# A change to a kernel

A Trainium2 kernel in raw Bass. Each change is traced through the code before it is run; then its result is given, and at the end why.

## The inputs

From the reference program:

~~~python
kernel_name = 'mk_dlrm_tower_d1_rec_r8_5e0371'
~~~

The reference program's inputs, by name, type and shape:

~~~text
r_dense_features: float32 [512, 128]
ids: int32 [512, 26]
tbl_0: float32 [1000, 128]
tbl_1: float32 [125000, 128]
tbl_2: float32 [1250, 128]
tbl_3: float32 [1250, 128]
tbl_4: float32 [12500, 128]
tbl_5: float32 [1250, 128]
tbl_6: float32 [12500, 128]
tbl_7: float32 [1250, 128]
tbl_8: float32 [12500, 128]
tbl_9: float32 [12500, 128]
tbl_10: float32 [1000, 128]
tbl_11: float32 [1000, 128]
tbl_12: float32 [1250, 128]
tbl_13: float32 [12500, 128]
tbl_14: float32 [1250, 128]
tbl_15: float32 [12500, 128]
tbl_16: float32 [1000, 128]
tbl_17: float32 [1250, 128]
tbl_18: float32 [1000, 128]
tbl_19: float32 [12500, 128]
tbl_20: float32 [12500, 128]
tbl_21: float32 [1250, 128]
tbl_22: float32 [1250, 128]
tbl_23: float32 [1000, 128]
tbl_24: float32 [1250, 128]
tbl_25: float32 [1000, 128]
W_top1: float32 [607, 512]
b_top1: float32 [512]
W_top2: float32 [512, 256]
b_top2: float32 [256]
W_top3: float32 [256, 1]
~~~

## The kernel

This version passes the check below.

~~~python
from contextlib import ExitStack
import concourse.bass as bass
from concourse import mybir
F32 = mybir.dt.float32
F32R = mybir.dt.float32r
I32 = mybir.dt.int32
U32 = mybir.dt.uint32
ALU = mybir.AluOpType
ACT = mybir.ActivationFunctionType
P = 128
N_TABLES = 26
N_FEATURES = N_TABLES + 1
PAD = 32
QUARTERS = 4
JQ = P // QUARTERS
GATHER_GROUP = 4
ONE_HOT_TABLES = [0, 10, 11, 16, 18, 23]
GATHERED_TABLES = [n for n in range(N_TABLES) if n not in ONE_HOT_TABLES]
N_ONE_HOT = len(ONE_HOT_TABLES)
N_GATHERED = len(GATHERED_TABLES)
SLOTS = [0] + [n + 1 for n in ONE_HOT_TABLES] + [n + 1 for n in GATHERED_TABLES]
LANES = 4
BLOCKS = -(-N_FEATURES // LANES)
BLOCK_ROWS = [min(LANES * c + LANES - 1, N_FEATURES - 1) for c in range(BLOCKS)]
BLOCK_AT = [sum(BLOCK_ROWS[:c]) for c in range(BLOCKS)]
PAIR_ROWS = sum(BLOCK_ROWS)
def dlrm_tower(nc, dense, ids_gather, ids_one_hot, tables, w_dense, w_pairs, b1, w2, b2, w3, out):
    batch = dense.shape[0]
    tiles = batch // P
    rows = tables[ONE_HOT_TABLES[0]].shape[0]
    KR = 125
    chunks = rows // KR
    hidden1 = w_dense.shape[2]
    hidden2 = w2.shape[1]
    n1, n2 = hidden1 // P, hidden2 // P
    assert all(tables[n].shape[0] == rows for n in ONE_HOT_TABLES) and rows == KR * chunks
    moved = 1 + N_GATHERED
    groups = [range(a, min(a + GATHER_GROUP, moved)) for a in range(0, moved, GATHER_GROUP)]
    NG = len(groups)
    SPAN = 2 * P
    units = [(n, h) for h in range(batch // SPAN) for n in range(N_ONE_HOT)]
    OH_RING = 4
    FIRST_JOBS = [("look", 0), ("move", 0), ("look", 1), ("look", 2), ("move", 1), ("look", 3), ("move", 2),
                  ("look", 4), ("move", 3), ("look", 5), ("look", 6), ("move", 4), ("move", 5)]
    FIRST_TILE_JOBS = [[("look", 7)], [("move", 0)], [("move", 1)], [("look", 8)],
                       [("look", 9), ("move", 2), ("move", 3), ("look", 10), ("move", 4), ("look", 11), ("move", 5)]]
    TILE_JOBS = [[], [("move", 0)], [("move", 1)], [], [("move", 2), ("move", 3), ("move", 4), ("move", 5)]]
    N_FIRST = len(FIRST_JOBS)
    LAST_LOOK = FIRST_JOBS.index(("look", N_ONE_HOT - 1)) + 1
    N_TILE = sum(map(len, TILE_JOBS))
    ROUNDS = (N_FIRST + sum(map(len, FIRST_TILE_JOBS))) // 2
    assert N_FIRST + sum(map(len, FIRST_TILE_JOBS)) == 2 * ROUNDS and N_TILE % 2 == 0
    def numbered(rounds, jobs, at):
        return [(2 * rounds + at + i, rounds + (at + i) // 2, (at + i) % 2, kind, what)
                for i, (kind, what) in enumerate(jobs)]
    def emptied_before(t, bank):
        if isinstance(t, int) and t == 0:
            return (N_FIRST + 1 - bank) // 2
        return N_TILE // 2 * t + ROUNDS - N_TILE // 2
    def jobs_at(t, point):
        if isinstance(t, int) and t == 0:
            return numbered(0, FIRST_TILE_JOBS[point], N_FIRST + sum(map(len, FIRST_TILE_JOBS[:point])))
        return numbered(emptied_before(t, 0), TILE_JOBS[point], sum(map(len, TILE_JOBS[:point])))
    first_jobs = numbered(0, FIRST_JOBS, 0)
    def move_job(t, g):
        jobs = first_jobs if t == 0 else [j for point in range(5) for j in jobs_at(t - 1, point)]
        return next(k for k, _, _, kind, what in jobs if (kind, what) == ("move", g))
    def look_job(u):
        jobs = first_jobs + [j for point in range(5) for j in jobs_at(0, point)]
        return next(k for k, _, _, kind, what in jobs if (kind, what) == ("look", u))
    HALF = JQ // 2
    def slot(m):
        return 0 if m == 0 else N_ONE_HOT + m
    with ExitStack() as ctx:
        def sb(name, shape, dt=F32):
            return ctx.enter_context(nc.sbuf_tensor(name, shape, dt))
        def psum(name, shape):
            return ctx.enter_context(nc.psum_tensor(name, shape, F32))
        def sem(name):
            return ctx.enter_context(nc.semaphore(name))
        ident = sb("ident", [P, P])
        row_id = sb("row_id", [KR, chunks])
        idx = sb("idx", [P, tiles, N_GATHERED], I32)
        ids_all = sb("ids_all", [KR, N_ONE_HOT, batch], I32)
        table = sb("table", [KR, N_ONE_HOT, chunks, P])
        table_hi = [sb(f"table_hi{n}", [KR, chunks, P], F32R) for n in range(N_ONE_HOT)]
        table_lo = [sb(f"table_lo{n}", [KR, chunks, P], F32R) for n in range(N_ONE_HOT)]
        one_hot = [sb(f"one_hot{i}", [KR, chunks, SPAN], F32R) for i in range(OH_RING)]
        looked_up = sb("looked_up", [P, N_ONE_HOT, batch])
        e = sb("e", [P, moved, P])
        eT = sb("eT", [P, P, PAD])
        gram = sb("gram", [P, LANES * BLOCKS, JQ])
        pairs_t = sb("pairs_t", [P, QUARTERS, PAIR_ROWS])
        pairs = sb("pairs", [PAIR_ROWS, LANES, P])
        wd = sb("wd", [P, 2, hidden1])
        wd_sum = sb("wd_sum", [P, hidden1])
        wp = sb("wp", [PAIR_ROWS, LANES, hidden1])
        w2s = sb("w2s", [P, n1, hidden2])
        w3s = sb("w3s", [P, n2])
        b1s = sb("b1s", [P, n1])
        b2s = sb("b2s", [P, n2])
        h1 = sb("h1", [P, n1, P])
        h2 = sb("h2", [P, n2, P])
        y = sb("y", [1, batch])
        ps_x = [psum(f"ps_x{i}", [P, GATHER_GROUP, P]) for i in range(2)]
        ps_g = [psum(f"ps_g{i}", [P, 512]) for i in range(2)]
        ps_t = [psum(f"ps_t{i}", [P, 4, P]) for i in range(2)]
        ps_h = [psum(f"ps_h{i}", [P, n1 // 2, P]) for i in range(2)]
        ps_z = [ps_g[i][:, 0:2 * P].rearrange("p (q s) -> p q s", q=2) for i in range(2)]
        ps_h2 = [ps_t[i][:, 0, :] for i in range(n2)]
        ps_y = ps_g[1][0:1, 0:P]
        s_idx = sem("s_idx")
        s_ids_all = [sem(f"s_ids_all{i}") for i in range(N_ONE_HOT)]
        s_table = [sem(f"s_table{i}") for i in range(N_ONE_HOT)]
        s_dense = sem("s_dense")
        s_wd = sem("s_wd")
        s_w = sem("s_w")
        s_wd_sum = sem("s_wd_sum")
        s_eT_read = sem("s_eT_read")
        s_gathered = [sem(f"s_gathered{i}") for i in range(NG)]
        s_const = sem("s_const")
        s_hi = sem("s_hi")
        s_lo = sem("s_lo")
        s_one_hot = sem("s_one_hot")
        s_zero = sem("s_zero")
        s_x = sem("s_x")
        s_emptied = [sem(f"s_emptied{i}") for i in range(2)]
        s_slots = sem("s_slots")
        s_gram = sem("s_gram")
        s_gram_act = sem("s_gram_act")
        s_gram_dve = sem("s_gram_dve")
        s_turn = sem("s_turn")
        s_turn_act = sem("s_turn_act")
        s_turn_dve = sem("s_turn_dve")
        s_pairs = sem("s_pairs")
        s_pairs_act = sem("s_pairs_act")
        s_pairs_dve = sem("s_pairs_dve")
        s_h1 = sem("s_h1")
        s_h1_act = sem("s_h1_act")
        s_h1_dve = sem("s_h1_dve")
        s_h2 = sem("s_h2")
        s_h2_act = sem("s_h2_act")
        s_h2_dve = sem("s_h2_dve")
        s_y = sem("s_y")
        s_y_row = sem("s_y_row")
        s_out = sem("s_out")
        def copies(kind, what, bank):
            if kind == "look":
                n, h = units[what]
                return [(looked_up[:, n, h * SPAN:(h + 1) * SPAN], bank[:, 0:2, :].rearrange("p a s -> p (a s)"))]
            group = groups[what]
            parts = [(0, 0, 1), (slot(1), 1, len(group))] if what == 0 else [(slot(group[0]), 0, len(group))]
            return [(eT[:, :, at:at + b - a].rearrange("p s f -> p f s"), bank[:, a:b, :]) for at, a, b in parts]
        block = ctx.enter_context(nc.Block())
        @block.sync
        def _(sp):
            for i, n in enumerate(ONE_HOT_TABLES):
                if i >= 2:
                    sp.wait_ge(s_lo, i - 1)
                sp.dma_start(ids_all[:, i, :], ids_one_hot[i].partition_broadcast(KR)).then_inc(s_ids_all[i], 16)
                sp.dma_start(table[:, i], tables[n].rearrange("(p c) d -> p c d", c=chunks)).then_inc(s_table[i], 16)
            sp.wait_ge(s_lo, N_ONE_HOT - 1)
            sp.dma_start(wd[:], w_dense.rearrange("s p n -> p s n")).then_inc(s_wd, 16)
            sp.wait_ge(s_lo, N_ONE_HOT)
            sp.dma_start(wp[:], w_pairs.rearrange("a p n -> p a n")).then_inc(s_w, 16)
            sp.dma_start(w2s[:], w2.rearrange("(c p) n -> p c n", p=P)).then_inc(s_w, 16)
            sp.dma_start(w3s[:], w3).then_inc(s_w, 16)
            sp.dma_start(b1s[:], b1).then_inc(s_w, 16)
            sp.dma_start(b2s[:], b2).then_inc(s_w, 16)
            for t in range(1, tiles):
                sp.wait_ge(s_x, move_job(t - 1, 0) + 1)
                sp.dma_start(e[:, 0, :], dense[t * P:(t + 1) * P, :]).then_inc(s_dense, 16)
            sp.wait_ge(s_y_row, tiles)
            sp.dma_start(out.rearrange("b o -> o b"), y[:]).then_inc(s_out, 16)
            sp.wait_ge(s_out, 16)
        @block.gpsimd
        def _(pool):
            pool.memset(ident[:], 0.0).then_inc(s_const, 1)
            pool.iota(row_id[:], [[1, chunks]], base=0, channel_multiplier=chunks,
                      allow_small_or_imprecise_dtypes=True).then_inc(s_const, 1)
            pool.wait_ge(s_const, 1)
            pool.affine_select(out=ident[:], in_=ident[:], compare_op=ALU.not_equal, fill=1.0, base=0,
                               pattern=[[-1, P]], channel_multiplier=1).then_inc(s_const, 1)
            pool.wait_ge(s_idx, 16)
            for t in range(tiles):
                for g, group in enumerate(groups):
                    if t:
                        pool.wait_ge(s_x, move_job(t - 1, g) + 1)
                    for m in group:
                        if m:
                            pool.indirect_dma_start(
                                e[:, m, :], None, tables[GATHERED_TABLES[m - 1]],
                                bass.IndirectOffsetOnAxis(ap=idx[:, t, m - 1:m].bitcast(U32), axis=0),
                            ).then_inc(s_gathered[g], 16)
        @block.scalar
        def _(act):
            def empty(jobs, banks=(0,)):
                for k, _, bank, kind, what in jobs:
                    if bank in banks:
                        act.wait_ge(s_x, k + 1)
                        for out, in_ in copies(kind, what, ps_x[bank]):
                            last = act.copy(out, in_)
                        last.then_inc(s_emptied[bank], 1)
            def tile(t, more):
                act.wait_ge(s_gram, 2 * t + 1)
                act.copy(gram[:, 0:N_FEATURES, 0:HALF].rearrange("p g j -> p j g"),
                         ps_g[0][:, 0:HALF * N_FEATURES].rearrange("p (j g) -> p j g", g=N_FEATURES)).then_inc(s_gram_act, 1)
                empty(jobs_at(t, 0) if more else [])
                act.wait_ge(s_turn, 2 * t + 1)
                for c in range(4):
                    last = act.copy(pairs_t[:, :, BLOCK_AT[c]:BLOCK_AT[c] + BLOCK_ROWS[c]],
                                    ps_t[0][:, c, :].rearrange("p (q f) -> p q f", f=PAD)[:, :, 0:BLOCK_ROWS[c]])
                last.then_inc(s_turn_act, 1)
                act.wait_ge(s_pairs, t + 1)
                act.copy(pairs[:, :, 0:2 * JQ].rearrange("p a (q j) -> p q a j", j=JQ),
                         ps_z[0][0:PAIR_ROWS].rearrange("p q (a j) -> p q a j", j=JQ)).then_inc(s_pairs_act, 1)
                if more:
                    act.wait_ge(s_eT_read, t + 1)
                    empty(jobs_at(t, 1) + jobs_at(t, 2))
                act.wait_ge(s_h1, 2 * t + 1)
                for n in range(n1 // 2):
                    act.activation(h1[:, n, :], ps_h[0][:, n, :], ACT.Relu, bias=b1s[:, n:n + 1]).then_inc(s_h1_act, 1)
                if more:
                    empty(jobs_at(t, 3))
                for n in range(0, n2, 2):
                    act.wait_ge(s_h2, n2 * t + n + 1)
                    act.activation(h2[:, n, :], ps_h2[n], ACT.Relu, bias=b2s[:, n:n + 1]).then_inc(s_h2_act, 1)
                if more:
                    empty(jobs_at(t, 4))
            act.dma_start(idx[:], ids_gather.rearrange("t p f -> p t f")).then_inc(s_idx, 16)
            act.dma_start(e[:, 0, :], dense[0:P, :]).then_inc(s_dense, 16)
            for n in range(N_ONE_HOT):
                act.wait_ge(s_table[n], 16)
                act.activation(table_hi[n][:], table[:, n], ACT.Copy).then_inc(s_hi, 1)
                if n:
                    empty(first_jobs[2 * n - 2:2 * n], (0, 1))
            empty(first_jobs[2 * N_ONE_HOT - 2:], (0, 1))
            act.wait_ge(s_w, 16 * 5)
            tile(0, True)
            with act.Fori(1, tiles - 1) as t:
                tile(t, True)
            tile(tiles - 1, False)
        @block.vector
        def _(dve):
            def empty(jobs):
                for k, _, bank, kind, what in jobs:
                    if bank == 1:
                        dve.wait_ge(s_x, k + 1)
                        for out, in_ in copies(kind, what, ps_x[1]):
                            last = dve.tensor_copy(out, in_)
                        last.then_inc(s_emptied[1], 1)
            def one_hot_rows(u):
                n, h = units[u]
                if u >= OH_RING:
                    dve.wait_ge(s_x, look_job(u - OH_RING) + 1)
                for c in range(chunks):
                    last = dve.tensor_scalar(one_hot[u % OH_RING][:, c, :], ids_all[:, n, h * SPAN:(h + 1) * SPAN],
                                             row_id[:, c:c + 1], None, ALU.is_equal)
                last.then_inc(s_one_hot, 1)
            def one_hot_slots(t):
                dve.tensor_copy(eT[:, :, 1:1 + N_ONE_HOT].rearrange("p s f -> p f s"),
                                looked_up[:, :, bass.ts(t, P)]).then_inc(s_slots, 1)
            def tile(t, more):
                dve.wait_ge(s_gram, 2 * t + 2)
                dve.tensor_copy(gram[:, 0:N_FEATURES, HALF:JQ].rearrange("p g j -> p j g"),
                                ps_g[1][:, 0:HALF * N_FEATURES].rearrange("p (j g) -> p j g", g=N_FEATURES)).then_inc(s_gram_dve, 1)
                empty(jobs_at(t, 0) if more else [])
                dve.wait_ge(s_turn, 2 * t + 2)
                for c in range(4, BLOCKS):
                    last = dve.tensor_copy(pairs_t[:, :, BLOCK_AT[c]:BLOCK_AT[c] + BLOCK_ROWS[c]],
                                           ps_t[1][:, c - 4, :].rearrange("p (q f) -> p q f", f=PAD)[:, :, 0:BLOCK_ROWS[c]])
                last.then_inc(s_turn_dve, 1)
                dve.wait_ge(s_pairs, t + 1)
                dve.tensor_copy(pairs[:, :, 2 * JQ:4 * JQ].rearrange("p a (q j) -> p q a j", j=JQ),
                                ps_z[1][0:PAIR_ROWS].rearrange("p q (a j) -> p q a j", j=JQ)).then_inc(s_pairs_dve, 1)
                if more:
                    dve.wait_ge(s_eT_read, t + 1)
                    empty(jobs_at(t, 1) + jobs_at(t, 2))
                if isinstance(t, int) and t == 0:
                    one_hot_rows(9)
                dve.wait_ge(s_h1, 2 * t + 2)
                for n in range(n1 // 2, n1):
                    dve.tensor_scalar(h1[:, n, :], ps_h[1][:, n - n1 // 2, :], b1s[:, n:n + 1], 0.0, ALU.add, ALU.max).then_inc(s_h1_dve, 1)
                if isinstance(t, int) and t == 0:
                    one_hot_rows(10)
                if more:
                    empty(jobs_at(t, 3))
                for n in range(1, n2, 2):
                    dve.wait_ge(s_h2, n2 * t + n + 1)
                    dve.tensor_scalar(h2[:, n, :], ps_h2[n], b2s[:, n:n + 1], 0.0, ALU.add, ALU.max).then_inc(s_h2_dve, 1)
                dve.wait_ge(s_y, t + 1)
                dve.tensor_copy(y[0:1, bass.ts(t, P)], ps_y).then_inc(s_y_row, 1)
                if isinstance(t, int) and t == 0:
                    one_hot_rows(11)
                if more:
                    one_hot_slots(t + 1)
                    empty(jobs_at(t, 4))
            dve.memset(eT[:, :, N_FEATURES:PAD], 0.0).then_inc(s_zero, 1)
            dve.memset(gram[:, N_FEATURES:LANES * BLOCKS, :], 0.0).then_inc(s_zero, 1)
            dve.wait_ge(s_const, 2)
            for n in range(N_ONE_HOT):
                dve.wait_ge(s_ids_all[n], 16)
                one_hot_rows(n)
                dve.wait_ge(s_hi, n + 1)
                dve.tensor_tensor(table_lo[n][:], table[:, n], table_hi[n][:].bitcast(F32),
                                  ALU.subtract).then_inc(s_lo, 1)
            one_hot_rows(6)
            for bank in range(2):
                dve.wait_ge(s_emptied[bank], sum(job[2] == bank for job in first_jobs[:LAST_LOOK]))
            one_hot_slots(0)
            dve.wait_ge(s_wd, 16)
            dve.tensor_tensor(wd_sum[:], wd[:, 0, :], wd[:, 1, :], ALU.add).then_inc(s_wd_sum, 1)
            one_hot_rows(7)
            one_hot_rows(8)
            dve.wait_ge(s_w, 16 * 5)
            tile(0, True)
            with dve.Fori(1, tiles - 1) as t:
                tile(t, True)
            tile(tiles - 1, False)
        @block.tensor
        def _(pe):
            def run(jobs, t):
                for k, emptied, bank, kind, what in jobs:
                    if not (isinstance(k, int) and k < 2):
                        pe.wait_ge(s_emptied[bank], emptied)
                    if kind == "look":
                        n, _ = units[what]
                        pe.wait_ge(s_one_hot, what + 1)
                        pe.wait_ge(s_lo, min(what + 1, N_ONE_HOT))
                        for half in (table_hi, table_lo):
                            for c in range(chunks):
                                last = pe.matmul(ps_x[bank][:, 0:2, :].rearrange("p a s -> p (a s)"), half[n][:, c, :],
                                                 one_hot[what % OH_RING][:, c, :],
                                                 start=(half is table_hi and c == 0),
                                                 stop=(half is table_lo and c == chunks - 1))
                    else:
                        if what == 0:
                            pe.wait_ge(s_dense, 16 * t + 16)
                        pe.wait_ge(s_gathered[what], 16 * len([m for m in groups[what] if m]) * (t + 1))
                        for i, m in enumerate(groups[what]):
                            last = pe.transpose(ps_x[bank][:, i, :], e[:, m, :], ident[:])
                    last.then_inc(s_x, 1)
            def tile(t, more):
                for bank in range(2):
                    pe.wait_ge(s_emptied[bank], emptied_before(t, bank))
                pe.wait_ge(s_slots, t + 1)
                for j in range(JQ):
                    at = (j % HALF) * N_FEATURES
                    for q in range(QUARTERS):
                        s = q * JQ + j
                        last = pe.matmul(ps_g[j // HALF][q * PAD:(q + 1) * PAD, at:at + N_FEATURES], eT[:, s, :],
                                         eT[:, s, 0:N_FEATURES], start=True, stop=True, tile_position=(0, q * PAD))
                    if j % HALF == HALF - 1:
                        last.then_inc(s_gram, 1)
                for n in range(n1):
                    last = pe.matmul(ps_h[n // 2][:, n % 2, :], wd_sum[:, n * P:(n + 1) * P], eT[:, :, 0],
                              start=(n % 2 == 0), stop=False, skip_group_check=True)
                last.then_inc(s_eT_read, 1)
                if more:
                    run(jobs_at(t, 0), t + 1)
                pe.wait_ge(s_gram_act, t + 1)
                pe.wait_ge(s_gram_dve, t + 1)
                for c in range(BLOCKS):
                    last = pe.transpose(ps_t[c // 4][:, c % 4, :],
                                        gram[:, LANES * c:LANES * c + LANES, :].rearrange("p g j -> p (g j)"), ident[:])
                    if c in (3, BLOCKS - 1):
                        last.then_inc(s_turn, 1)
                if more:
                    run(jobs_at(t, 1), t + 1)
                pe.wait_ge(s_turn_act, t + 1)
                pe.wait_ge(s_turn_dve, t + 1)
                for q in range(QUARTERS):
                    last = pe.transpose(ps_z[q // 2][0:PAIR_ROWS, q % 2, :], pairs_t[:, q, :], ident[:])
                last.then_inc(s_pairs, 1)
                if more:
                    run(jobs_at(t, 2), t + 1)
                pe.wait_ge(s_pairs_act, t + 1)
                pe.wait_ge(s_pairs_dve, t + 1)
                for n in range(n1):
                    for a in range(LANES):
                        last = pe.matmul(ps_h[n // 2][:, n % 2, :], wp[:, a, n * P:(n + 1) * P], pairs[:, a, :],
                                         start=False, stop=(a == LANES - 1), skip_group_check=True)
                    if n % 2:
                        last.then_inc(s_h1, 1)
                if more:
                    run(jobs_at(t, 3), t + 1)
                for n in range(n2):
                    for k in range(n1):
                        if n == 0 and k < n1 // 2:
                            pe.wait_ge(s_h1_act, (n1 // 2) * t + k + 1)
                        elif n == 0:
                            pe.wait_ge(s_h1_dve, (n1 // 2) * t + k - n1 // 2 + 1)
                        last = pe.matmul(ps_h2[n], w2s[:, k, n * P:(n + 1) * P], h1[:, k, :],
                                         start=(k == 0), stop=(k == n1 - 1))
                    last.then_inc(s_h2, 1)
                pe.wait_ge(s_h2_act, t + 1)
                pe.wait_ge(s_h2_dve, t + 1)
                for n in range(n2):
                    last = pe.matmul(ps_y, w3s[:, n:n + 1], h2[:, n, :], start=(n == 0), stop=(n == n2 - 1))
                last.then_inc(s_y, 1)
                if more:
                    run(jobs_at(t, 4), t + 1)
                    pe.wait_ge(s_y_row, t + 1)
            pe.wait_ge(s_const, 3)
            run(first_jobs, 0)
            pe.wait_ge(s_wd_sum, 1)
            pe.wait_ge(s_w, 16 * 5)
            pe.wait_ge(s_zero, 2)
            tile(0, True)
            with pe.Fori(1, tiles - 1) as t:
                tile(t, True)
            tile(tiles - 1, False)
def kernel(**inputs):
    import numpy as np
    import concourse.bacc as bacc
    from concourse.bass_utils import run_bass_kernel_spmd
    nc = bacc.Bacc("TRN2", target_bir_lowering=False, num_devices=1)
    given = {name: np.asarray(a) for name, a in inputs.items()}
    batch = given["ids"].shape[0]
    w1 = given["W_top1"]
    zero_row = w1.shape[0]
    row_of, at = {}, P
    for i in range(N_FEATURES):
        for j in range(i + 1, N_FEATURES):
            row_of[i, j] = at
            at += 1
    order = np.full((LANES, PAIR_ROWS), zero_row)
    for a in range(LANES):
        for c in range(BLOCKS):
            g = LANES * c + a
            for f in range(min(g, N_FEATURES - 1) if g < N_FEATURES else 0):
                order[a, BLOCK_AT[c] + f] = row_of[min(SLOTS[f], SLOTS[g]), max(SLOTS[f], SLOTS[g])]
    w1_padded = np.concatenate([w1, np.zeros((1, w1.shape[1]), w1.dtype)])
    arrays = {
        "dense": given["r_dense_features"],
        "ids_gather": given["ids"][:, GATHERED_TABLES].reshape(batch // P, P, N_GATHERED),
        "ids_one_hot": given["ids"].T[ONE_HOT_TABLES],
        "w_dense": np.stack([w1[:P], w1[-P:]]),
        "w_pairs": w1_padded[order],
        "b1": given["b_top1"].reshape(-1, P).T,
        "w2": given["W_top2"],
        "b2": given["b_top2"].reshape(-1, P).T,
        "w3": given["W_top3"].reshape(-1, P).T,
    }
    arrays.update({f"tbl_{n}": given[f"tbl_{n}"] for n in range(N_TABLES)})
    arrays = {name: np.ascontiguousarray(a) for name, a in arrays.items()}
    ap = {name: nc.dram_tensor(name, a.shape, mybir.dt.from_np(a.dtype), kind="ExternalInput").ap()
          for name, a in arrays.items()}
    out = nc.dram_tensor("y_out", (batch, 1), F32, kind="ExternalOutput").ap()
    dlrm_tower(nc, ap["dense"], ap["ids_gather"], ap["ids_one_hot"], [ap[f"tbl_{n}"] for n in range(N_TABLES)],
               ap["w_dense"], ap["w_pairs"], ap["b1"], ap["w2"], ap["b2"], ap["w3"], out)
    r = run_bass_kernel_spmd(nc, [arrays], core_ids=[0])
    return r.results[0]["y_out"]
~~~

## The check

Each version is built for the chip and then run in the instruction-level simulator with its race detector on. The run must end, and the outputs must be finite and agree with the reference within bounds. A version can fail by a data race, a semaphore race, a deadlock, NaN or inf, wrong values, a read of memory that it has not written, or a refusal by the build. The simulator fills memory that was never written with NaN and refuses most reads of bytes that still belong to an earlier tile. The race detector takes semaphore waits and drains, with what follows from them, as order. Queue order serves between TensorE's matmuls and transposes, except in the row-tile case below; on another engine it does not order a compute instruction's write after an earlier compute instruction's read, whatever the distance. It also counts as data races, when nothing orders them, two engines on one PSUM bank and 32-partition quadrant, reads included; two matmuls from different row tiles of one tiling mode into one bank and quadrant; and two Pool instructions in which different Q7 cores both read or both write the same 16 partitions, the cores being counted from each operand's start partition. A wait on an engine's compute instruction covers its earlier compute instructions. Most reads of SBUF or PSUM bytes last written under another tensor's name are refused, padding included.

## Change 1, to the kernel above

~~~diff
--- before.py
+++ after.py
@@ -30,9 +30,11 @@
     rows = tables[ONE_HOT_TABLES[0]].shape[0]
     KR = 125
     chunks = rows // KR
+    SPREAD = KR // 16 * 16
     hidden1 = w_dense.shape[2]
     hidden2 = w2.shape[1]
     n1, n2 = hidden1 // P, hidden2 // P
+    assert n1 == 4 and n2 == 2 and tiles == 4
     assert all(tables[n].shape[0] == rows for n in ONE_HOT_TABLES) and rows == KR * chunks
     moved = 1 + N_GATHERED
     groups = [range(a, min(a + GATHER_GROUP, moved)) for a in range(0, moved, GATHER_GROUP)]
@@ -40,34 +42,30 @@
     SPAN = 2 * P
     units = [(n, h) for h in range(batch // SPAN) for n in range(N_ONE_HOT)]
     OH_RING = 4
-    FIRST_JOBS = [("look", 0), ("move", 0), ("look", 1), ("look", 2), ("move", 1), ("look", 3), ("move", 2),
-                  ("look", 4), ("move", 3), ("look", 5), ("look", 6), ("move", 4), ("move", 5)]
-    FIRST_TILE_JOBS = [[("look", 7)], [("move", 0)], [("move", 1)], [("look", 8)],
-                       [("look", 9), ("move", 2), ("move", 3), ("look", 10), ("move", 4), ("look", 11), ("move", 5)]]
-    TILE_JOBS = [[], [("move", 0)], [("move", 1)], [], [("move", 2), ("move", 3), ("move", 4), ("move", 5)]]
-    N_FIRST = len(FIRST_JOBS)
-    LAST_LOOK = FIRST_JOBS.index(("look", N_ONE_HOT - 1)) + 1
-    N_TILE = sum(map(len, TILE_JOBS))
-    ROUNDS = (N_FIRST + sum(map(len, FIRST_TILE_JOBS))) // 2
-    assert N_FIRST + sum(map(len, FIRST_TILE_JOBS)) == 2 * ROUNDS and N_TILE % 2 == 0
-    def numbered(rounds, jobs, at):
-        return [(2 * rounds + at + i, rounds + (at + i) // 2, (at + i) % 2, kind, what)
-                for i, (kind, what) in enumerate(jobs)]
-    def emptied_before(t, bank):
-        if isinstance(t, int) and t == 0:
-            return (N_FIRST + 1 - bank) // 2
-        return N_TILE // 2 * t + ROUNDS - N_TILE // 2
-    def jobs_at(t, point):
-        if isinstance(t, int) and t == 0:
-            return numbered(0, FIRST_TILE_JOBS[point], N_FIRST + sum(map(len, FIRST_TILE_JOBS[:point])))
-        return numbered(emptied_before(t, 0), TILE_JOBS[point], sum(map(len, TILE_JOBS[:point])))
-    first_jobs = numbered(0, FIRST_JOBS, 0)
+    JOBS = [
+        [[("look", 0)], [("move", 0), ("look", 1)], [("look", 2), ("move", 1)], [("look", 3)],
+         [("move", 2), ("look", 4), ("move", 3), ("look", 5), ("look", 6), ("move", 4), ("move", 5)]],
+        [[("look", 7)], [("look", 8)], [("move", 0), ("move", 1)], [("look", 9)],
+         [("move", 2), ("look", 10), ("move", 3), ("look", 11), ("move", 4), ("move", 5)]],
+    ] + [[[], [("move", 0)], [("move", 1)], [("move", 2)], [("move", 3), ("move", 4), ("move", 5)]]
+         for _ in range(tiles - 2)]
+    PARTS = 5
+    numbered, count = [], 0
+    for parts in JOBS:
+        numbered.append([])
+        for part in parts:
+            numbered[-1].append([(count + i, (count + i) % 2, kind, what) for i, (kind, what) in enumerate(part)])
+            count += len(part)
+    job_number = {(at if kind == "move" else 0, kind, what): k
+                  for at, parts in enumerate(numbered) for part in parts for k, _, kind, what in part}
     def move_job(t, g):
-        jobs = first_jobs if t == 0 else [j for point in range(5) for j in jobs_at(t - 1, point)]
-        return next(k for k, _, _, kind, what in jobs if (kind, what) == ("move", g))
+        return job_number[t, "move", g]
     def look_job(u):
-        jobs = first_jobs + [j for point in range(5) for j in jobs_at(0, point)]
-        return next(k for k, _, _, kind, what in jobs if (kind, what) == ("look", u))
+        return job_number[0, "look", u]
+    def in_bank(bank, jobs):
+        return (jobs + 1 - bank) // 2
+    def jobs_until(t):
+        return sum(len(part) for parts in JOBS[:t + 1] for part in parts)
     HALF = JQ // 2
     def slot(m):
         return 0 if m == 0 else N_ONE_HOT + m
@@ -81,7 +79,7 @@
         ident = sb("ident", [P, P])
         row_id = sb("row_id", [KR, chunks])
         idx = sb("idx", [P, tiles, N_GATHERED], I32)
-        ids_all = sb("ids_all", [KR, N_ONE_HOT, batch], I32)
+        ids_all = sb("ids_all", [P, N_ONE_HOT, batch], I32)
         table = sb("table", [KR, N_ONE_HOT, chunks, P])
         table_hi = [sb(f"table_hi{n}", [KR, chunks, P], F32R) for n in range(N_ONE_HOT)]
         table_lo = [sb(f"table_lo{n}", [KR, chunks, P], F32R) for n in range(N_ONE_HOT)]
@@ -105,10 +103,10 @@
         ps_x = [psum(f"ps_x{i}", [P, GATHER_GROUP, P]) for i in range(2)]
         ps_g = [psum(f"ps_g{i}", [P, 512]) for i in range(2)]
         ps_t = [psum(f"ps_t{i}", [P, 4, P]) for i in range(2)]
-        ps_h = [psum(f"ps_h{i}", [P, n1 // 2, P]) for i in range(2)]
+        ps_h = [psum(f"ps_h{i}", [P, 4, P]) for i in range(2)]
+        ps_h2 = [ps_h[i][:, 2, :] for i in range(n2)]
+        ps_y = ps_h[1][0:1, 3, :]
         ps_z = [ps_g[i][:, 0:2 * P].rearrange("p (q s) -> p q s", q=2) for i in range(2)]
-        ps_h2 = [ps_t[i][:, 0, :] for i in range(n2)]
-        ps_y = ps_g[1][0:1, 0:P]
         s_idx = sem("s_idx")
         s_ids_all = [sem(f"s_ids_all{i}") for i in range(N_ONE_HOT)]
         s_table = [sem(f"s_table{i}") for i in range(N_ONE_HOT)]
@@ -155,11 +153,13 @@
         @block.sync
         def _(sp):
             for i, n in enumerate(ONE_HOT_TABLES):
-                if i >= 2:
-                    sp.wait_ge(s_lo, i - 1)
-                sp.dma_start(ids_all[:, i, :], ids_one_hot[i].partition_broadcast(KR)).then_inc(s_ids_all[i], 16)
-                sp.dma_start(table[:, i], tables[n].rearrange("(p c) d -> p c d", c=chunks)).then_inc(s_table[i], 16)
-            sp.wait_ge(s_lo, N_ONE_HOT - 1)
+                if i >= 3:
+                    sp.wait_ge(s_lo, i - 2)
+                sp.dma_start(ids_all[:, i, :], ids_one_hot[i].partition_broadcast(P)).then_inc(s_ids_all[i], 16)
+                rows_of = tables[n].rearrange("(p c) d -> p c d", c=chunks)
+                sp.dma_start(table[0:SPREAD, i], rows_of[0:SPREAD]).then_inc(s_table[i], 16)
+                sp.dma_start(table[SPREAD:KR, i], rows_of[SPREAD:KR]).then_inc(s_table[i], 16)
+            sp.wait_ge(s_lo, N_ONE_HOT - 2)
             sp.dma_start(wd[:], w_dense.rearrange("s p n -> p s n")).then_inc(s_wd, 16)
             sp.wait_ge(s_lo, N_ONE_HOT)
             sp.dma_start(wp[:], w_pairs.rearrange("a p n -> p a n")).then_inc(s_w, 16)
@@ -194,58 +194,87 @@
                             ).then_inc(s_gathered[g], 16)
         @block.scalar
         def _(act):
-            def empty(jobs, banks=(0,)):
-                for k, _, bank, kind, what in jobs:
+            def empty(t, part, banks=(0,)):
+                for k, bank, kind, what in numbered[t][part]:
                     if bank in banks:
                         act.wait_ge(s_x, k + 1)
+                        if kind == "move" and t:
+                            act.wait_ge(s_eT_read, t)
                         for out, in_ in copies(kind, what, ps_x[bank]):
                             last = act.copy(out, in_)
                         last.then_inc(s_emptied[bank], 1)
-            def tile(t, more):
+            def gram_out(t):
                 act.wait_ge(s_gram, 2 * t + 1)
                 act.copy(gram[:, 0:N_FEATURES, 0:HALF].rearrange("p g j -> p j g"),
                          ps_g[0][:, 0:HALF * N_FEATURES].rearrange("p (j g) -> p j g", g=N_FEATURES)).then_inc(s_gram_act, 1)
-                empty(jobs_at(t, 0) if more else [])
+            def turn_out(t):
                 act.wait_ge(s_turn, 2 * t + 1)
                 for c in range(4):
                     last = act.copy(pairs_t[:, :, BLOCK_AT[c]:BLOCK_AT[c] + BLOCK_ROWS[c]],
                                     ps_t[0][:, c, :].rearrange("p (q f) -> p q f", f=PAD)[:, :, 0:BLOCK_ROWS[c]])
                 last.then_inc(s_turn_act, 1)
+            def pairs_out(t):
                 act.wait_ge(s_pairs, t + 1)
                 act.copy(pairs[:, :, 0:2 * JQ].rearrange("p a (q j) -> p q a j", j=JQ),
                          ps_z[0][0:PAIR_ROWS].rearrange("p q (a j) -> p q a j", j=JQ)).then_inc(s_pairs_act, 1)
-                if more:
-                    act.wait_ge(s_eT_read, t + 1)
-                    empty(jobs_at(t, 1) + jobs_at(t, 2))
+            def layer1_out(t):
                 act.wait_ge(s_h1, 2 * t + 1)
                 for n in range(n1 // 2):
                     act.activation(h1[:, n, :], ps_h[0][:, n, :], ACT.Relu, bias=b1s[:, n:n + 1]).then_inc(s_h1_act, 1)
-                if more:
-                    empty(jobs_at(t, 3))
-                for n in range(0, n2, 2):
-                    act.wait_ge(s_h2, n2 * t + n + 1)
-                    act.activation(h2[:, n, :], ps_h2[n], ACT.Relu, bias=b2s[:, n:n + 1]).then_inc(s_h2_act, 1)
-                if more:
-                    empty(jobs_at(t, 4))
+            def layer2_out(t):
+                act.wait_ge(s_h2, 2 * t + 1)
+                act.activation(h2[:, 0, :], ps_h2[0], ACT.Relu, bias=b2s[:, 0:1]).then_inc(s_h2_act, 1)
+            def high_halves(n):
+                act.wait_ge(s_table[n], 32)
+                act.activation(table_hi[n][:], table[:, n], ACT.Copy).then_inc(s_hi, 1)
             act.dma_start(idx[:], ids_gather.rearrange("t p f -> p t f")).then_inc(s_idx, 16)
             act.dma_start(e[:, 0, :], dense[0:P, :]).then_inc(s_dense, 16)
-            for n in range(N_ONE_HOT):
-                act.wait_ge(s_table[n], 16)
-                act.activation(table_hi[n][:], table[:, n], ACT.Copy).then_inc(s_hi, 1)
-                if n:
-                    empty(first_jobs[2 * n - 2:2 * n], (0, 1))
-            empty(first_jobs[2 * N_ONE_HOT - 2:], (0, 1))
+            high_halves(0)
+            for part in range(PARTS):
+                high_halves(part + 1)
+                empty(0, part, (0, 1))
+            gram_out(0)
+            empty(1, 0)
+            turn_out(0)
+            empty(1, 1)
+            pairs_out(0)
+            for part in range(2, PARTS):
+                empty(1, part)
             act.wait_ge(s_w, 16 * 5)
-            tile(0, True)
-            with act.Fori(1, tiles - 1) as t:
-                tile(t, True)
-            tile(tiles - 1, False)
+            gram_out(1)
+            layer1_out(0)
+            turn_out(1)
+            layer2_out(0)
+            pairs_out(1)
+            empty(2, 1)
+            empty(2, 2)
+            layer1_out(1)
+            empty(2, 3)
+            layer2_out(1)
+            empty(2, 4)
+            for t in range(2, tiles):
+                more = t + 1 < tiles
+                gram_out(t)
+                turn_out(t)
+                if more:
+                    empty(t + 1, 1)
+                pairs_out(t)
+                if more:
+                    empty(t + 1, 2)
+                layer1_out(t)
+                if more:
+                    empty(t + 1, 3)
+                layer2_out(t)
+                if more:
+                    empty(t + 1, 4)
         @block.vector
         def _(dve):
-            def empty(jobs):
-                for k, _, bank, kind, what in jobs:
+            def empty(t, part):
+                for k, bank, kind, what in numbered[t][part]:
                     if bank == 1:
                         dve.wait_ge(s_x, k + 1)
+                        if kind == "move":
+                            dve.wait_ge(s_eT_read, t)
                         for out, in_ in copies(kind, what, ps_x[1]):
                             last = dve.tensor_copy(out, in_)
                         last.then_inc(s_emptied[1], 1)
@@ -254,47 +283,42 @@
                 if u >= OH_RING:
                     dve.wait_ge(s_x, look_job(u - OH_RING) + 1)
                 for c in range(chunks):
-                    last = dve.tensor_scalar(one_hot[u % OH_RING][:, c, :], ids_all[:, n, h * SPAN:(h + 1) * SPAN],
+                    last = dve.tensor_scalar(one_hot[u % OH_RING][:, c, :], ids_all[0:KR, n, h * SPAN:(h + 1) * SPAN],
                                              row_id[:, c:c + 1], None, ALU.is_equal)
                 last.then_inc(s_one_hot, 1)
             def one_hot_slots(t):
+                done = look_job(N_ONE_HOT * (t * P // SPAN + 1) - 1) + 1
+                for bank in range(2):
+                    dve.wait_ge(s_emptied[bank], in_bank(bank, done))
+                if t:
+                    dve.wait_ge(s_eT_read, t)
                 dve.tensor_copy(eT[:, :, 1:1 + N_ONE_HOT].rearrange("p s f -> p f s"),
-                                looked_up[:, :, bass.ts(t, P)]).then_inc(s_slots, 1)
-            def tile(t, more):
+                                looked_up[:, :, t * P:(t + 1) * P]).then_inc(s_slots, 1)
+            def gram_out(t):
                 dve.wait_ge(s_gram, 2 * t + 2)
                 dve.tensor_copy(gram[:, 0:N_FEATURES, HALF:JQ].rearrange("p g j -> p j g"),
                                 ps_g[1][:, 0:HALF * N_FEATURES].rearrange("p (j g) -> p j g", g=N_FEATURES)).then_inc(s_gram_dve, 1)
-                empty(jobs_at(t, 0) if more else [])
+            def turn_out(t):
                 dve.wait_ge(s_turn, 2 * t + 2)
                 for c in range(4, BLOCKS):
                     last = dve.tensor_copy(pairs_t[:, :, BLOCK_AT[c]:BLOCK_AT[c] + BLOCK_ROWS[c]],
                                            ps_t[1][:, c - 4, :].rearrange("p (q f) -> p q f", f=PAD)[:, :, 0:BLOCK_ROWS[c]])
                 last.then_inc(s_turn_dve, 1)
+            def pairs_out(t):
                 dve.wait_ge(s_pairs, t + 1)
                 dve.tensor_copy(pairs[:, :, 2 * JQ:4 * JQ].rearrange("p a (q j) -> p q a j", j=JQ),
                                 ps_z[1][0:PAIR_ROWS].rearrange("p q (a j) -> p q a j", j=JQ)).then_inc(s_pairs_dve, 1)
-                if more:
-                    dve.wait_ge(s_eT_read, t + 1)
-                    empty(jobs_at(t, 1) + jobs_at(t, 2))
-                if isinstance(t, int) and t == 0:
-                    one_hot_rows(9)
+            def layer1_out(t):
                 dve.wait_ge(s_h1, 2 * t + 2)
                 for n in range(n1 // 2, n1):
-                    dve.tensor_scalar(h1[:, n, :], ps_h[1][:, n - n1 // 2, :], b1s[:, n:n + 1], 0.0, ALU.add, ALU.max).then_inc(s_h1_dve, 1)
-                if isinstance(t, int) and t == 0:
-                    one_hot_rows(10)
-                if more:
-                    empty(jobs_at(t, 3))
-                for n in range(1, n2, 2):
-                    dve.wait_ge(s_h2, n2 * t + n + 1)
-                    dve.tensor_scalar(h2[:, n, :], ps_h2[n], b2s[:, n:n + 1], 0.0, ALU.add, ALU.max).then_inc(s_h2_dve, 1)
+                    dve.tensor_scalar(h1[:, n, :], ps_h[1][:, n - n1 // 2, :], b1s[:, n:n + 1], 0.0,
+                                      ALU.add, ALU.max).then_inc(s_h1_dve, 1)
+            def layer2_out(t):
+                dve.wait_ge(s_h2, 2 * t + 2)
+                dve.tensor_scalar(h2[:, 1, :], ps_h2[1], b2s[:, 1:2], 0.0, ALU.add, ALU.max).then_inc(s_h2_dve, 1)
+            def output_out(t):
                 dve.wait_ge(s_y, t + 1)
-                dve.tensor_copy(y[0:1, bass.ts(t, P)], ps_y).then_inc(s_y_row, 1)
-                if isinstance(t, int) and t == 0:
-                    one_hot_rows(11)
-                if more:
-                    one_hot_slots(t + 1)
-                    empty(jobs_at(t, 4))
+                dve.tensor_copy(y[0:1, t * P:(t + 1) * P], ps_y).then_inc(s_y_row, 1)
             dve.memset(eT[:, :, N_FEATURES:PAD], 0.0).then_inc(s_zero, 1)
             dve.memset(gram[:, N_FEATURES:LANES * BLOCKS, :], 0.0).then_inc(s_zero, 1)
             dve.wait_ge(s_const, 2)
@@ -305,24 +329,61 @@
                 dve.tensor_tensor(table_lo[n][:], table[:, n], table_hi[n][:].bitcast(F32),
                                   ALU.subtract).then_inc(s_lo, 1)
             one_hot_rows(6)
-            for bank in range(2):
-                dve.wait_ge(s_emptied[bank], sum(job[2] == bank for job in first_jobs[:LAST_LOOK]))
             one_hot_slots(0)
             dve.wait_ge(s_wd, 16)
             dve.tensor_tensor(wd_sum[:], wd[:, 0, :], wd[:, 1, :], ALU.add).then_inc(s_wd_sum, 1)
             one_hot_rows(7)
             one_hot_rows(8)
+            gram_out(0)
+            empty(1, 0)
+            turn_out(0)
+            one_hot_rows(9)
+            empty(1, 1)
+            pairs_out(0)
+            empty(1, 2)
+            one_hot_rows(10)
+            empty(1, 3)
+            one_hot_rows(11)
+            one_hot_slots(1)
+            empty(1, 4)
             dve.wait_ge(s_w, 16 * 5)
-            tile(0, True)
-            with dve.Fori(1, tiles - 1) as t:
-                tile(t, True)
-            tile(tiles - 1, False)
+            gram_out(1)
+            layer1_out(0)
+            turn_out(1)
+            layer2_out(0)
+            pairs_out(1)
+            output_out(0)
+            empty(2, 1)
+            empty(2, 2)
+            layer1_out(1)
+            empty(2, 3)
+            layer2_out(1)
+            output_out(1)
+            one_hot_slots(2)
+            empty(2, 4)
+            for t in range(2, tiles):
+                more = t + 1 < tiles
+                gram_out(t)
+                turn_out(t)
+                if more:
+                    empty(t + 1, 1)
+                pairs_out(t)
+                if more:
+                    empty(t + 1, 2)
+                layer1_out(t)
+                if more:
+                    empty(t + 1, 3)
+                layer2_out(t)
+                output_out(t)
+                if more:
+                    one_hot_slots(t + 1)
+                    empty(t + 1, 4)
         @block.tensor
         def _(pe):
-            def run(jobs, t):
-                for k, emptied, bank, kind, what in jobs:
-                    if not (isinstance(k, int) and k < 2):
-                        pe.wait_ge(s_emptied[bank], emptied)
+            def run(t, part):
+                for k, bank, kind, what in numbered[t][part]:
+                    if k >= 2:
+                        pe.wait_ge(s_emptied[bank], in_bank(bank, k))
                     if kind == "look":
                         n, _ = units[what]
                         pe.wait_ge(s_one_hot, what + 1)
@@ -340,24 +401,29 @@
                         for i, m in enumerate(groups[what]):
                             last = pe.transpose(ps_x[bank][:, i, :], e[:, m, :], ident[:])
                     last.then_inc(s_x, 1)
-            def tile(t, more):
-                for bank in range(2):
-                    pe.wait_ge(s_emptied[bank], emptied_before(t, bank))
-                pe.wait_ge(s_slots, t + 1)
-                for j in range(JQ):
-                    at = (j % HALF) * N_FEATURES
+            def grams(t, half):
+                if half == 0:
+                    for bank in range(2):
+                        pe.wait_ge(s_emptied[bank], in_bank(bank, jobs_until(t)))
+                    pe.wait_ge(s_slots, t + 1)
+                    if t:
+                        pe.wait_ge(s_pairs_act, t)
+                        pe.wait_ge(s_pairs_dve, t)
+                for j in range(HALF):
                     for q in range(QUARTERS):
-                        s = q * JQ + j
-                        last = pe.matmul(ps_g[j // HALF][q * PAD:(q + 1) * PAD, at:at + N_FEATURES], eT[:, s, :],
-                                         eT[:, s, 0:N_FEATURES], start=True, stop=True, tile_position=(0, q * PAD))
-                    if j % HALF == HALF - 1:
-                        last.then_inc(s_gram, 1)
+                        s = q * JQ + half * HALF + j
+                        last = pe.matmul(ps_g[half][q * PAD:(q + 1) * PAD, j * N_FEATURES:(j + 1) * N_FEATURES],
+                                         eT[:, s, :], eT[:, s, 0:N_FEATURES], start=True, stop=True,
+                                         tile_position=(0, q * PAD))
+                last.then_inc(s_gram, 1)
+            def dense_part(t):
                 for n in range(n1):
+                    if t and n == 2:
+                        pe.wait_ge(s_y_row, t)
                     last = pe.matmul(ps_h[n // 2][:, n % 2, :], wd_sum[:, n * P:(n + 1) * P], eT[:, :, 0],
-                              start=(n % 2 == 0), stop=False, skip_group_check=True)
+                                     start=(n % 2 == 0), stop=False, skip_group_check=True)
                 last.then_inc(s_eT_read, 1)
-                if more:
-                    run(jobs_at(t, 0), t + 1)
+            def turn(t):
                 pe.wait_ge(s_gram_act, t + 1)
                 pe.wait_ge(s_gram_dve, t + 1)
                 for c in range(BLOCKS):
@@ -365,51 +431,88 @@
                                         gram[:, LANES * c:LANES * c + LANES, :].rearrange("p g j -> p (g j)"), ident[:])
                     if c in (3, BLOCKS - 1):
                         last.then_inc(s_turn, 1)
-                if more:
-                    run(jobs_at(t, 1), t + 1)
+            def pair_turn(t):
                 pe.wait_ge(s_turn_act, t + 1)
                 pe.wait_ge(s_turn_dve, t + 1)
                 for q in range(QUARTERS):
                     last = pe.transpose(ps_z[q // 2][0:PAIR_ROWS, q % 2, :], pairs_t[:, q, :], ident[:])
                 last.then_inc(s_pairs, 1)
-                if more:
-                    run(jobs_at(t, 2), t + 1)
-                pe.wait_ge(s_pairs_act, t + 1)
-                pe.wait_ge(s_pairs_dve, t + 1)
-                for n in range(n1):
+            def layer1(t, half):
+                if half == 0:
+                    pe.wait_ge(s_pairs_act, t + 1)
+                    pe.wait_ge(s_pairs_dve, t + 1)
+                for n in range(2 * half, 2 * half + 2):
                     for a in range(LANES):
-                        last = pe.matmul(ps_h[n // 2][:, n % 2, :], wp[:, a, n * P:(n + 1) * P], pairs[:, a, :],
+                        last = pe.matmul(ps_h[half][:, n % 2, :], wp[:, a, n * P:(n + 1) * P], pairs[:, a, :],
                                          start=False, stop=(a == LANES - 1), skip_group_check=True)
-                    if n % 2:
-                        last.then_inc(s_h1, 1)
-                if more:
-                    run(jobs_at(t, 3), t + 1)
+                last.then_inc(s_h1, 1)
+            def layer2(t):
                 for n in range(n2):
                     for k in range(n1):
-                        if n == 0 and k < n1 // 2:
-                            pe.wait_ge(s_h1_act, (n1 // 2) * t + k + 1)
-                        elif n == 0:
-                            pe.wait_ge(s_h1_dve, (n1 // 2) * t + k - n1 // 2 + 1)
+                        if n == 0 and k == 0:
+                            pe.wait_ge(s_h1_act, 2 * t + 2)
+                        elif n == 0 and k >= 2:
+                            pe.wait_ge(s_h1_dve, 2 * t + k - 1)
                         last = pe.matmul(ps_h2[n], w2s[:, k, n * P:(n + 1) * P], h1[:, k, :],
                                          start=(k == 0), stop=(k == n1 - 1))
                     last.then_inc(s_h2, 1)
+            def layer3(t):
                 pe.wait_ge(s_h2_act, t + 1)
                 pe.wait_ge(s_h2_dve, t + 1)
                 for n in range(n2):
                     last = pe.matmul(ps_y, w3s[:, n:n + 1], h2[:, n, :], start=(n == 0), stop=(n == n2 - 1))
                 last.then_inc(s_y, 1)
-                if more:
-                    run(jobs_at(t, 4), t + 1)
-                    pe.wait_ge(s_y_row, t + 1)
             pe.wait_ge(s_const, 3)
-            run(first_jobs, 0)
+            for part in range(PARTS):
+                run(0, part)
             pe.wait_ge(s_wd_sum, 1)
+            pe.wait_ge(s_zero, 2)
+            grams(0, 0)
+            grams(0, 1)
+            dense_part(0)
+            run(1, 0)
+            turn(0)
+            run(1, 1)
+            pair_turn(0)
+            for part in range(2, PARTS):
+                run(1, part)
             pe.wait_ge(s_w, 16 * 5)
-            pe.wait_ge(s_zero, 2)
-            tile(0, True)
-            with pe.Fori(1, tiles - 1) as t:
-                tile(t, True)
-            tile(tiles - 1, False)
+            grams(1, 0)
+            layer1(0, 0)
+            grams(1, 1)
+            layer1(0, 1)
+            turn(1)
+            layer2(0)
+            pair_turn(1)
+            layer3(0)
+            dense_part(1)
+            run(2, 1)
+            run(2, 2)
+            layer1(1, 0)
+            layer1(1, 1)
+            run(2, 3)
+            layer2(1)
+            layer3(1)
+            run(2, 4)
+            for t in range(2, tiles):
+                more = t + 1 < tiles
+                grams(t, 0)
+                grams(t, 1)
+                dense_part(t)
+                turn(t)
+                if more:
+                    run(t + 1, 1)
+                pair_turn(t)
+                if more:
+                    run(t + 1, 2)
+                layer1(t, 0)
+                layer1(t, 1)
+                if more:
+                    run(t + 1, 3)
+                layer2(t)
+                layer3(t)
+                if more:
+                    run(t + 1, 4)
 def kernel(**inputs):
     import numpy as np
     import concourse.bacc as bacc
~~~

### Trace

1. The diff, hunk by hunk.
 - `SPREAD = KR // 16 * 16` = 112, plus an assert on n1, n2 and tiles.
 - The job lists become static `JOBS`, `numbered`, `job_number`, `in_bank` and `jobs_until`.
 - `ids_all` gets 128 partitions.
 - `ps_h` grows to [P,4,P]; `ps_h2` becomes slot 2 of each `ps_h` bank and `ps_y` slot 3 of `ps_h[1]`.
 - SP staggers by 3, splits each table load in two, and issues `wd` one step earlier.
 - ACT, DVE and PE lose their `Fori` loops. Tile 0's upper layers are interleaved with tile 1's lower ones. `s_eT_read` is waited on per move, `s_table` at 32, `s_y_row` before n == 2 of `dense_part`.

2. Constants. The old code's waits fit two `s_h1` increments per tile, so n1 = 4; `W_top2` is [512, 256], so n2 = 2. Twelve looks over six tables mean batch 512, so tiles = 4. `moved` is 21, giving six groups. `JOBS` has 13, 11, 6 and 6 jobs, k = 0..12, 13..23, 24..29, 30..35. Tile 0 has looks 0-6 and moves 0-5; tile 1 has looks 7-11 and six moves. Each appears once.

3. PSUM space. Four pairs of 2 KiB per partition make 16 KiB, exactly the eight banks, each tensor a whole bank. It fits.

4. Loads. Does anything read a table before both pieces land? Pieces 0:112 and 112:125 each add 16, and `act.wait_ge(s_table[n], 32)` is the full sum. DVE's subtraction follows `s_hi`. `ids_all` is written on 0:128 and read on 0:KR, matching the one-hot output's 125 partitions. `wd` waits for `s_lo` 4, which DVE supplies without `wd`. The loads are ordered.

5. Job semaphores. `in_bank(0,k)` = (k+1)//2 and `in_bank(1,k)` = k//2 count the earlier jobs of that bank. k=2 waits for `s_emptied[0]` at 1; k=13 for `s_emptied[1]` at 6; k=35 for 17. ACT increments bank 1 for k ≤ 12, DVE afterwards. Could increments of both be pending at one wait? DVE's k=13 needs `s_x` 14, and PE issued k=13 only after ACT's six, so the increments are ordered.

6. The start, for deadlock. `high_halves(4)` follows the emptying of part 2 (look 2, move 1). Look 2 needs `s_lo` 3 and `s_one_hot` 3, both from tables 0..2; SP's loads for i=3,4,5 need only `s_lo` 1,2,3. `one_hot_rows(4)` waits for look 0 (`s_x` 1), rows 5 for look 1 (3), rows 6 for look 2 (4). `one_hot_slots(0)` computes done = 9+1, five per bank, emptied by ACT alone. No cycle.

7. Tile 0 with tile 1's jobs. PE: grams, dense_part, k=13, turn, k=14, pair_turn, k=15.. DVE has rows 7 and 8 before `gram_out(0)`, so k=13 and k=14 have their one-hots. Rows 9 wait for `s_x` 10, rows 10 for 11, rows 11 for look 7 at 14. Look 9 is k=17, look 10 k=19, look 11 k=21; DVE makes rows 11 before `empty(1, 4)` handles 19, 21, 23. k=21 waits for ten bank-1 jobs, including 19, which DVE empties first. `one_hot_slots(1)` needs look 5 and `s_eT_read` 1, both past. All progress.

8. Does a move for tile 1 overwrite `eT` while tile 0 reads it? ACT and DVE both wait on `s_eT_read` ≥ 1; `dense_part(0)` is PE's last reader, and a completed TensorE instruction covers earlier ones. Tile 2 waits for 2, after `grams(1, ...)` and `dense_part(1)`; tile 3 for 3. Slots are also guarded by `if t: dve.wait_ge(s_eT_read, t)`. Looks 6-11 write `looked_up` columns 256:512, while slots 0 and 1 read 0:256; slots 2 wait for look 11. These accesses close.

9. The interleaved middle. PE: grams(1,0), layer1(0,0), grams(1,1), layer1(0,1), turn(1), layer2(0), pair_turn(1), layer3(0), dense_part(1). ACT: `s_gram` 3, `s_h1` 1, `s_turn` 3, `s_h2` 1, `s_pairs` 2. DVE: 4, 2, 4, 2, 2, then `s_y` 1. The consumers stand in PE's production order. turn(1) needs both gram counts at 2; layer2(0) needs `s_h1_act` 2 and `s_h1_dve` 2; pair_turn(1) needs both turn counts at 2; dense_part(1) n=2 needs `s_y_row` 1, reached after layer3(0). Each preceding consumer has its input already.

10. Buffer reuse there. `gram` is rewritten after `s_gram` 3 or 4, beyond turn(0). `pairs_t` is rewritten after `s_turn` 3 or 4, beyond pair_turn(0). `pairs` is rewritten after `s_pairs` 2, beyond layer1(0,1). `h1` for tile 1 waits for `s_h1` 3 or 4, beyond layer2(0); `h2` for `s_h2` 3 or 4, beyond layer3(0). `ps_g` is rewritten after `s_pairs_act` and `s_pairs_dve`, and pair_turn(1) follows the gram copies through turn(1). No reuse is open.

11. The shared `ps_h` banks. Does a start in slot 2 destroy an open layer-1 sum? The Trainium skill's PSUM page says a start clears a whole bank's written bits in the quadrants touched, not its data. layer2(0) starts after layer1(0) ends, and dense_part(1) comes after layer3(0), so no sum is open. dense n=0 clears the bank and n=1 overwrites its clear columns; from there to layer1 PE writes only other banks, so accumulation holds.

12. Collisions: that page also makes two engines on one bank and quadrant an error. layer2 n=0 writes `ps_h[0]` after `s_h1_act` 2t+2; n=1 writes `ps_h[1]` after the k=3 wait for `s_h1_dve` 2t+2. layer3 writes `ps_y` after `s_h2_dve`. dense n=0 follows `s_h2_act` through layer3; n=2 waits for `s_y_row` t, which covers DVE's read of `ps_y`. layer1(t,1) writes bank 1 while ACT reads bank 0. Every pair is separate or ordered.

13. Later trips. Tile 2's `run(2,4)` has k=27, 28, 29; 29 needs DVE's emptying of 27, placed after `output_out(1)`, whose layer3(1) precedes the run. grams(2,0) wants 15 per bank of 30 jobs, and slots 3. For t=2, k=30 comes between turn and pair_turn on PE, and between turn_out and pairs_out on ACT. For t=3, `more` is false; the last `s_y_row` reaches 4 and SP stores.

14. Weights: b1s, b2s, wp, w2s and w3s are first used after `s_w` 80 on each engine, and `wd_sum` after `s_wd_sum`. The moved waits still precede their readers.

15. The riskiest new access is `ps_y` and `ps_h2` inside the layer-1 banks; it closes with `pe.wait_ge(s_y_row, t)` and the `s_h1`/`s_h2` waits in layers 2 and 3. No fault was found, so a pass is forecast, with the residual risk in the many reordered waits.

Verdict before the run: it passes the check (chance of passing: 88 in 100).

### Result

The version passed the check.

## Why change 1 passed

A near version failed with a data race:

~~~text
PsumBankConflict: PSUM bank conflict (core 0): PE WRITE(ps_h0) and the earlier Activation READ(ps_h0) both use PSUM bank 6, partitions 0-31, and nothing orders them: the earlier instruction is Activation instruction #36 and engine PE is only synchronized with Activation instructions through #35.
Prior Instruction I-428 : ACT Activation out=[dt.float32@h1_set+128:[[512, 128], [1, 128]]] in=[dt.float32@ps_h0_set+128:[[512, 128], [1, 128]], dt.float32@b1s_set+1:[[4, 128], [1, 1]], 1, 0] func=ActivationFunctionType.Relu  update:S[s_h1_act]++1
[cut]
~~~

From that version to this one:

~~~diff
--- before.py
+++ after.py
@@ -46,6 +46,6 @@
         [[("look", 0)], [("move", 0), ("look", 1)], [("look", 2), ("move", 1)], [("look", 3)],
          [("move", 2), ("look", 4), ("move", 3), ("look", 5), ("look", 6), ("move", 4), ("move", 5)]],
-        [[("look", 7)], [("look", 8)], [("move", 0), ("move", 1), ("look", 9)],
-         [("move", 2), ("look", 10), ("move", 3), ("look", 11)], [("move", 4), ("move", 5)]],
+        [[("look", 7)], [("look", 8)], [("move", 0), ("move", 1)], [("look", 9)],
+         [("move", 2), ("look", 10), ("move", 3), ("look", 11), ("move", 4), ("move", 5)]],
     ] + [[[], [("move", 0)], [("move", 1)], [("move", 2)], [("move", 3), ("move", 4), ("move", 5)]]
          for _ in range(tiles - 2)]
@@ -341,9 +341,9 @@
             empty(1, 1)
             pairs_out(0)
+            empty(1, 2)
             one_hot_rows(10)
-            empty(1, 2)
+            empty(1, 3)
             one_hot_rows(11)
             one_hot_slots(1)
-            empty(1, 3)
             empty(1, 4)
             dve.wait_ge(s_w, 16 * 5)
@@ -450,7 +450,7 @@
                 for n in range(n2):
                     for k in range(n1):
-                        if n == 0 and k < 2:
-                            pe.wait_ge(s_h1_act, 2 * t + k + 1)
-                        elif n == 0:
+                        if n == 0 and k == 0:
+                            pe.wait_ge(s_h1_act, 2 * t + 2)
+                        elif n == 0 and k >= 2:
                             pe.wait_ge(s_h1_dve, 2 * t + k - 1)
                         last = pe.matmul(ps_h2[n], w2s[:, k, n * P:(n + 1) * P], h1[:, k, :],
~~~

The easiest place to break is layer 2's output, which now shares a PSUM bank with layer 1's. `ps_h2 = [ps_h[i][:, 2, :] for i in range(n2)]` puts layer 2's n = 0 result in `ps_h[0]`, the bank from which ACT still reads layer 1 through two Relu activations. The rule, on the Trainium skill's PSUM page and enforced by the message, is that two engines may not be on one bank and quadrant at once, whatever the columns.

The line that keeps it right is `pe.wait_ge(s_h1_act, 2 * t + 2)`, placed at `n == 0 and k == 0`, before the first write into that bank. It waits for both ACT reads of the tile. The near version waited for `2 * t + k + 1`, which at k = 0 is only the first read. Its first matmul could then write while the second Relu, reading `ps_h0_set+128`, was unordered: PE was "only synchronized with Activation instructions through #35" while the reader was #36.

The other bank is covered by order: n = 1 comes after the k = 3 wait, `s_h1_dve` at 2t + 2. The next tile's `dense_part` is held by `s_h2_act` through `layer3` for bank 0, and by `pe.wait_ge(s_y_row, t)` for bank 1.

The trace in hindsight. The forecast was right. Step 12 decided it: it names `s_h1_act` at 2t+2 before layer 2 writes `ps_h[0]`, the very wait whose weaker form failed in the near version.

One order in the trace is worth checking. Step 6 says "`high_halves(4)` follows the emptying of part 2". The loop runs `high_halves(part + 1)` before `empty(0, part, (0, 1))`, so `high_halves(4)` follows part 2 and precedes part 3; that is what was said, and its counts (`s_lo` 3, `s_one_hot` 3) hold. 

The result settles, for the simulator, the doubts over the reordered waits and the shared banks. The run on a chip is not run.

To carry over. When a matmul output moves into a PSUM bank that another engine still reads, check that the wait before the first write covers that engine's last read of the bank, not only the operand the matmul needs first.
